# A change to a kernel

A Trainium2 kernel in raw Bass. Each change is traced through the code before it is run; then its result is given, and at the end why.

## The inputs

The reference program's inputs, by name, type and shape:

~~~text
x: float32 [32, 64, 512]
ctx_4096: float32 [32, 64, 512]
pos_BxS2: int32 [32, 64]
mask_BxSxS2_ik0: int32 [32, 64, 64]
L0_xattn_Wq: float32 [512, 4096]
L0_xattn_Wk: float32 [512, 1024]
L0_xattn_Wv: float32 [512, 1024]
L0_xattn_Wo: float32 [4096, 512]
L0_ffn_kernel: float32 [512, 512]
L0_ffn_bias: float32 [512]
~~~

## The kernel

This version passes the check below. Parts that the changes do not touch are left out, as marked.

~~~python
from contextlib import ExitStack
import numpy as np
import concourse.bass as bass
from concourse import mybir
F32 = mybir.dt.float32
F32R = mybir.dt.float32r
BF16 = mybir.dt.bfloat16
FP16 = mybir.dt.float16
I32 = mybir.dt.int32
U32 = mybir.dt.uint32
U8 = mybir.dt.uint8
ALU = mybir.AluOpType
ACT = mybir.ActivationFunctionType
AX = mybir.AxisListType
HALVES = 2
GROUPS = 8
CHUNKS = 2
STEPS = HALVES * GROUPS * CHUNKS
PAIRS = 4 * STEPS
HALF = 8 * GROUPS
RING = 2
WO_RING = 6
PROJ = 3
SCALE = float(1.0 / np.sqrt(np.float32(128.0)))
FIRST = -4
END = PAIRS + 13
ROWS = slice(0, 64), slice(64, 128)
X_AT = {-2: 4, -1: 5, 0: 6, 1: 7} | {HALF - 4 + t: 8 + t for t in range(8)}
ROPE_AT = {t: 4 + t for t in range(4)} | {HALF - 4 + t: 8 + t for t in range(8)}
FFN_AT = {HALF + 4 + t: t for t in range(8)} | {PAIRS + 2 + t: 8 + t for t in range(8)}
def is_last(n):
    return n > PAIRS + 1 and n in FFN_AT
def v_tile(n):
    s, t = (n - 3) // 4, (n - 3) % 4
    return (s, t) if 0 <= s < STEPS and (s // 2) % 2 == 0 else None
def v_count(s, t):
    return 4 * (2 * (s // 4) + s % 2) + t + 1
def x_place(T):
    return 16 * (T // 8) + T % 8 // 4, T % 4
def quant_parts(n):
    return [divmod(3 * (n - 10) + r, 17) for r in range(3) if n >= 10 and 3 * (n - 10) + r < 17 * 8]
def weight_stream():
# ... lines 43 to 58 left out
STREAM = weight_stream()
PLACE = {w[1:]: i for i, w in enumerate(STREAM)}
def streamed(n, early):
    return [i for i, w in enumerate(STREAM) if w[0] == n and (w[1] == "o" and w[3] >= 2) == early]
def lo_on_dve(i):
    _, kind, a, _ = STREAM[i]
    return kind == "c" and a < 2 or kind == "v" and a < 2
def lo_count(i):
    return sum(lo_on_dve(j) == lo_on_dve(i) for j in range(i + 1))
def kind_count(i):
    return sum(STREAM[j][1] == STREAM[i][1] for j in range(i + 1))
# ... lines 70 to 90 left out
BANKS = bank_uses()
BANK = {use: i % PROJ for i, use in enumerate(BANKS)}
BEFORE = {use: BANKS[i - PROJ] if i >= PROJ else None for i, use in enumerate(BANKS)}
def tiles(s):
    return [8 * (s // 16) + 4 * (s % 2) + t for t in range(4)]
def build(nc, x, ctxT, pos, mask, wq, wk, wv, wo, fkT, fbias, table, eye, out):
    ctx = ExitStack()
    with ctx:
        def sb(name, shape, dt):
            return ctx.enter_context(nc.sbuf_tensor(name, shape, dt))
        def pb(name, shape):
            return ctx.enter_context(nc.psum_tensor(name, shape, F32))
        def sem(name):
            return ctx.enter_context(nc.semaphore(name))
        XH, XL = sb("XH", [128, 4, 1024], F32R), sb("XL", [128, 4, 1024], F32R)
        CH, CL = sb("CH", [128, 4, 1024], F32R), sb("CL", [128, 4, 1024], F32R)
        acc = sb("acc", [128, 8, 512], F32)
        COS, SIN = sb("COS", [128, 1024], F32), sb("SIN", [128, 1024], F32)
        qT = sb("qT", [128, 2, 8, 4, 64], F32)
        kT = sb("kT", [128, 2, 512], F32)
        VS, PS = sb("VS", [128, 2, 8, 256], F32R), sb("PS", [128, 2, 256], F32R)
        QH, QL = sb("QH", [128, 4, 4, 128], F32R), sb("QL", [128, 4, 4, 128], F32R)
        KH, KL = sb("KH", [128, 4, 128], F32R), sb("KL", [128, 4, 128], F32R)
        UH, UL = sb("UH", [128, 4, 256], F32R), sb("UL", [128, 4, 256], F32R)
        OH, OL = sb("OH", [128, WO_RING, 512], F32R), sb("OL", [128, WO_RING, 512], F32R)
        raw = sb("raw", [128, RING, 512], F32)
        rawx, rawm = sb("rawx", [128, 512], F32), sb("rawm", [128, 512], F32)
        AH, AL = sb("AH", [128, 2, 4, 128], F32R), sb("AL", [128, 2, 4, 128], F32R)
        t2 = sb("t2", [128, 512], F32)
        PL = sb("PL", [128, 2, 256], F32R)
        sm = sb("sm", [128, 2, 256], F32)
        ident = sb("ident", [128, 128], F32)
        mk = sb("mk", [128, 8, 128], U8)
        W4 = sb("W4", [128, 4, 512], BF16)
        F = sb("F", [128, 1024], FP16)
        FH, FL = (F[:, 512 * i:512 * i + 512].rearrange("p (k t) -> p k t", k=4) for i in range(2))
        tiny = sb("tiny", [128, 76], F32)
        st6, mv0, ve0, rs0 = tiny[:, 0:6], tiny[:, 6:8], tiny[:, 8:9], tiny[:, 9:10]
        mhalf, neg = tiny[:, 10:11], tiny[:, 11:12]
        nmx, rsum, rinv = tiny[:, 12:16], tiny[:, 16:20], tiny[:, 20:24]
        idx = tiny[:, 28:44]
        amax, pw = tiny[:, 44:60], tiny[:, 60:76]
        proj = pb("proj", [128, PROJ, 512])
        pS = pb("pS", [128, 512])
        pT = pb("pT", [128, 512])
        pV = pb("pV", [128, 2, 512])
        pO = pb("pO", [128, 512])
        d_pos, d_eye, d_fk = sem("d_pos"), sem("d_eye"), sem("d_fk")
        d_x = [sem(f"d_x{j}") for j in range(8)]
        d_out = [sem(f"d_out{j}") for j in range(8)]
        d_raw = [sem(f"d_raw{j}") for j in range(RING)]
        d_rawx, d_rawm = sem("d_rawx"), sem("d_rawm")
        d_cs = [sem(f"d_cs{j}") for j in range(8)]
        e_xt, e_ct, e_qp, e_kp, e_vp = sem("e_xt"), sem("e_ct"), sem("e_qp"), sem("e_kp"), sem("e_vp")
        e_qk, e_pt, e_pv, e_op = sem("e_qk"), sem("e_pt"), sem("e_pv"), sem("e_op")
        e_ft, e_fm, e_wt = sem("e_ft"), sem("e_fm"), sem("e_wt")
        a_hi, a_xh, a_cs, a_sc, a_ex = sem("a_hi"), sem("a_xh"), sem("a_cs"), sem("a_sc"), sem("a_ex")
        a_ph, a_px, a_ah, a_vh, a_fh, a_w4 = (sem("a_ph"), sem("a_px"), sem("a_ah"), sem("a_vh"), sem("a_fh"),
                                              sem("a_w4"))
        v_const, v_idx, v_stat, v_xn, v_fn = sem("v_const"), sem("v_idx"), sem("v_stat"), sem("v_xn"), sem("v_fn")
        v_lo, v_xl, v_qc, v_qs, v_kc, v_ks = sem("v_lo"), sem("v_xl"), sem("v_qc"), sem("v_qs"), sem("v_kc"), sem("v_ks")
        v_sm, v_mx, v_ri, v_pn, v_pl, v_al = sem("v_sm"), sem("v_mx"), sem("v_ri"), sem("v_pn"), sem("v_pl"), sem("v_al")
        v_vl, v_ac, v_mk, v_fl, v_fa, v_q = sem("v_vl"), sem("v_ac"), sem("v_mk"), sem("v_fl"), sem("v_fa"), sem("v_q")
        g_lo, g_qr, g_kr, g_rs, g_fb = sem("g_lo"), sem("g_qr"), sem("g_kr"), sem("g_rs"), sem("g_fb")
        def freed(use):
            kind, i = use
            return {"x": (v_xl, i + 1), "q": (v_qs, i + 1), "k": (v_ks, i + 1), "v": (v_vl, i + 1),
                    "f": (v_fl, i + 1), "m": (v_fa, i + 1), "w": (a_w4, i + 1)}[kind]
        def lo_made(i):
            return (v_lo if lo_on_dve(i) else g_lo), lo_count(i)
        def weight(kind, a, b):
            k4 = lambda r: r.rearrange("p (k d) -> p k d", k=4)
            g = a % GROUPS
            if kind == "q":
                return QH[:, b], QL[:, b], wq[4 * g + b], k4
            if kind == "k":
                return KH[:, :, :], KL[:, :, :], wk[g], k4
            if kind == "v":
                c = slice(128 * (a % 2), 128 * (a % 2) + 128)
                return UH[:, :, c], UL[:, :, c], wv[g], k4
            if kind == "o":
                r = (4 * a + b) % WO_RING
                return OH[:, r], OL[:, r], wo[4 * g + b], lambda v: v
            c = slice(512 * (a % 2) + 128 * b, 512 * (a % 2) + 128 * b + 128)
            return CH[:, :, c], CL[:, :, c], ctxT[8 * (a // 16) + 4 * (a % 2) + b], k4
        def x_norm(T):
            if T < 4:
                return qT[:, 0].rearrange("p a h t -> p (a h t)")[:, 512 * T:512 * T + 512]
            if T < 6:
                return qT[:, 1].rearrange("p a h t -> p (a h t)")[:, 512 * T - 1024:512 * T - 512]
            return rawx[:, :]
        def x_source(T):
            return acc[:, T, :] if T < 8 else rawx[:, :]
        def cs_rows(T):
            if T < 2:
                return sm[:, T]
            if T < 4:
                return t2[:, 256 * T - 512:256 * T - 256]
            if T < 8:
                return qT[:, 1].rearrange("p a h t -> p (a h t)")[:, 256 * T - 1024:256 * T - 768]
            return F[:, 512 * (T % 2):512 * (T % 2) + 512].bitcast(F32)
        def cs_turned(T):
            where = (pS, pT, pO, pV[:, 0])[T] if T < 4 else pS
            return where[:, 256:512].rearrange("p (k t) -> p k t", k=2)
        def ln_place(T):
            if T is not None and T < 4:
                return amax[:, 2 * T:2 * T + 2], amax[:, 8 + T:9 + T], amax[:, 12 + T:13 + T]
            return mv0, ve0, rs0
        ln_order = [("x", T) for T in range(4)]
        for n in range(FIRST, END):
            if n in X_AT:
                ln_order.append(("x", X_AT[n]))
            if n in FFN_AT:
                ln_order.append(("f", FFN_AT[n]))
        LN = {use: i for i, use in enumerate(ln_order)}
# ... lines 206 to 212 left out
        RAWM = {use: i for i, use in enumerate(rawm_order)}
        RAWM_LOADED, filled = {}, 0
        for use in rawm_order:
            filled += 32 if use[0] == "mask" else 16
            RAWM_LOADED[use] = filled
        def rawm_freed(use):
            i = RAWM[use]
            if not i:
                return None
            kind, j = rawm_order[i - 1]
            return {"mask": (v_mk, j + 1), "fk": (v_q, 20 * j + 20), "bias": (g_fb, j + 1)}[kind]
        def mask_at(n):
            return n - 1 if 0 <= n - 1 < 8 else n - (HALF - 2) + 8 if 0 <= n - (HALF - 2) < 8 else None
        block = ctx.enter_context(nc.Block())
        @block.sync
        def _(sp):
            def load_stream(n, early):
                for i in streamed(n, early):
                    _, kind, a, b = STREAM[i]
                    _, _, src, view = weight(kind, a, b)
                    if i >= RING:
                        s, v = lo_made(i - RING)
                        sp.wait_ge(s, v)
                    sp.dma_start(view(raw[:, i % RING, :]), src).then_inc(d_raw[i % RING], 16)
            def load_bias(f):
                s, v = rawm_freed(("bias", f))
                sp.wait_ge(s, v)
                sp.dma_start(rawm[:, :], fbias).then_inc(d_rawm, 16)
            def store(f):
                sp.wait_ge(v_fa, f + 1)
                sp.dma_start(out[f], acc[:, f % 8, :]).then_inc(d_out[f % 8], 16)
            sp.dma_start(idx.bitcast(I32), pos).then_inc(d_pos, 16)
            sp.dma_start(acc[:, 0, :], x[0]).then_inc(d_x[0], 16)
            sp.dma_start(ident[:, :], eye).then_inc(d_eye, 16)
# ... lines 247 to 249 left out
            for n in range(FIRST, END):
                if is_last(n):
                    load_bias(FFN_AT[n])
                if n in X_AT and X_AT[n] >= 8:
                    T = X_AT[n]
# ... lines 255 to 263 left out
                if m is not None:
# ... lines 265 to 267 left out
                    for i in range(2):
                        sp.dma_start(rawm[64 * i:64 * i + 64, 0:128].rearrange("q (b k) -> q b k", b=2).bitcast(I32),
                                     mask[2 * m:2 * m + 2].rearrange("b q k -> q b k")).then_inc(d_rawm, 16)
                for i, c in quant_parts(n):
                    rows = fkT[i // 2][:, 256 * (i % 2):256 * (i % 2) + 256]
                    if c == 0:
                        if i:
                            sp.wait_ge(v_q, 20 * i)
                        sp.dma_start(F[:, 0:512].bitcast(F32), rows).then_inc(d_fk, 16)
                    if c == 13:
                        s, v = rawm_freed(("fk", i))
                        sp.wait_ge(s, v)
                        sp.dma_start(rawm[:, 0:256], rows).then_inc(d_rawm, 16)
                if n - 1 in FFN_AT and n - 1 < PAIRS:
                    store(FFN_AT[n - 1])
# ... lines 283 to 292 left out
        def _(pe):
            def three(dst, left, right):
                last = len(left) - 1
                for k, ((lh, ll), (rh, rl)) in enumerate(zip(left, right)):
                    pe.matmul(dst, lh, rh, start=k == 0, stop=False)
                    pe.matmul(dst, lh, rl, start=False, stop=False)
                    made = pe.matmul(dst, ll, rh, start=False, stop=k == last)
                return made
            def bank(use):
                before = BEFORE[use]
                if before:
                    s, v = freed(before)
                    pe.wait_ge(s, v)
                return BANK[use]
            def turn(b, src, n):
                for k in range(n):
                    made = pe.transpose(proj[:, b, 128 * k:128 * k + 128], src[:, 128 * k:128 * k + 128], ident[:, :])
                return made
            def turn_x(T):
                b = bank(("x", T))
                pe.wait_ge(v_xn, T + 1)
                turn(b, x_norm(T), 4).then_inc(e_xt, 1)
            def turn_f(f):
                b = bank(("f", f))
                pe.wait_ge(v_fn, f + 1)
                turn(b, rawx, 4).then_inc(e_ft, 1)
            def turn_rope(T):
                v = cs_turned(T)
                pe.wait_ge(d_cs[T % 8], 16 * (T // 8) + 16)
                if T in ROPE_AT.values():
                    n = next(n for n in ROPE_AT if ROPE_AT[n] == T)
                    if n - 5 >= 0:
                        pe.wait_ge(a_sc, n - 4)
                    pe.wait_ge(a_cs, 2 * T)
                for k in range(2):
                    made = pe.transpose(v[:, k], cs_rows(T)[:, 128 * k:128 * k + 128], ident[:, :])
                made.then_inc(e_ct, 1)
            def ffn(f):
                b = bank(("m", f))
                pe.wait_ge(v_fl, f + 1)
                if f == 0:
                    pe.wait_ge(a_w4, 8)
                for k in range(4):
                    pe.matmul(proj[:, b, :], FH[:, k], W4[:, k], start=k == 0, stop=False)
                    made = pe.matmul(proj[:, b, :], FL[:, k], W4[:, k], start=False, stop=k == 3)
                made.then_inc(e_fm, 1)
            def project_q(n):
                s, h = n // 4, n % 4
                b = bank(("q", n))
                c = slice(512 * (s % 2), 512 * (s % 2) + 512)
                pe.wait_ge(*lo_made(PLACE["q", s // 2, h]))
                if h == 0 and s % 16 < 2:
                    pe.wait_ge(v_xl, tiles(s)[3] + 1)
                three(proj[:, b, :], [(QH[:, h, k], QL[:, h, k]) for k in range(4)],
                      [(XH[:, k, c], XL[:, k, c]) for k in range(4)]).then_inc(e_qp, 1)
            def project_k(s):
                b = bank(("k", s))
                c = slice(512 * (s % 2), 512 * (s % 2) + 512)
                pe.wait_ge(*lo_made(PLACE["k", s // 2, 0]))
                if s % 16 < 2:
                    for t in range(4):
                        pe.wait_ge(*lo_made(PLACE["c", s, t]))
                three(proj[:, b, :], [(KH[:, k], KL[:, k]) for k in range(4)],
                      [(CH[:, k, c], CL[:, k, c]) for k in range(4)]).then_inc(e_kp, 1)
            def project_v(s, t):
                j = 4 * (s % 2) + t
                c = slice(128 * j, 128 * j + 128)
                b = bank(("v", v_count(s, t) - 1))
                for G in (s // 2, s // 2 + 1):
                    pe.wait_ge(*lo_made(PLACE["v", G, 0]))
                pe.wait_ge(*lo_made(PLACE["c", s - s % 16 + s % 2, t]))
                three(proj[:, b, 0:256], [(CH[:, k, c], CL[:, k, c]) for k in range(4)],
                      [(UH[:, k, :], UL[:, k, :]) for k in range(4)]).then_inc(e_vp, 1)
            def scores(m):
                s, p = m // 4, m % 4
                pe.wait_ge(g_qr, 4 * s + 4)
                pe.wait_ge(g_kr, s + 1)
                if m:
                    pe.wait_ge(a_sc, m)
                if m + 4 in ROPE_AT:
                    pe.wait_ge(a_cs, 2 * ROPE_AT[m + 4] + 2)
                for hp in range(2):
                    for b in range(2):
                        made = pe.matmul(pS[:, 128 * hp + 64 * b:128 * hp + 64 * b + 64],
                                         qT[:, s % 2, 2 * p + b, 2 * hp:2 * hp + 2, :].rearrange("p h t -> p (h t)"),
                                         kT[:, s % 2, 128 * p + 64 * b:128 * p + 64 * b + 64], start=True, stop=True)
                made.then_inc(e_qk, 1)
            def turn_p(m):
                pe.wait_ge(v_pn, m + 1)
                if m:
                    pe.wait_ge(v_pl, 2 * m)
                for hp in range(2):
                    made = pe.transpose(pT[:, 128 * hp:128 * hp + 128], sm[:, m % 2, 128 * hp:128 * hp + 128],
                                        ident[:, :])
                made.then_inc(e_pt, 1)
            def values(m):
                s, p = m // 4, m % 4
                G = s // 2
                j = 4 * (s % 2) + p
                c = slice(128 * (G % 2), 128 * (G % 2) + 128)
                pe.wait_ge(v_pl, 2 * m + 2)
                if not m:
                    pe.wait_ge(v_const, 4)
                pe.wait_ge(a_px, 2 * m + 2)
                pe.wait_ge(v_vl, v_count(s - 2 * (G % 2), p))
                if m:
                    pe.wait_ge(v_al, m)
                for b in range(2):
                    pe.matmul(pV[:, b, 0:256], VS[:, b, j, c], PS[:, b, :], start=True, stop=False)
                    made = pe.matmul(pV[:, b, 0:256], VS[:, b, j, c], PL[:, b, :], start=False, stop=True)
                made.then_inc(e_pv, 1)
            def project_o(m):
                G = m // 8
                rs = [(4 * G + h) % WO_RING for h in range(4)]
                pe.wait_ge(v_al, m + 1)
                if m:
                    pe.wait_ge(v_ac, m)
                if m % 8:
                    three(pO[:, :], [(AH[:, m % 2, h], AL[:, m % 2, h]) for h in range(4)],
                          [(OH[:, r], OL[:, r]) for r in rs]).then_inc(e_op, 1)
                    return
                for h in range(4):
                    pe.wait_ge(a_hi, PLACE["o", G, h] + 1)
                    for a in (AH, AL):
                        pe.matmul(pO[:, :], a[:, m % 2, h], OH[:, rs[h]], start=h == 0 and a is AH, stop=False)
                for h in range(4):
                    pe.wait_ge(*lo_made(PLACE["o", G, h]))
                    made = pe.matmul(pO[:, :], AH[:, m % 2, h], OL[:, rs[h]], start=False, stop=h == 3)
                made.then_inc(e_op, 1)
            pe.wait_ge(d_eye, 16)
            for T in range(4):
# ... lines 424 to 426 left out
            for n in range(FIRST, END):
# ... lines 428 to 446 left out
                for i, c in quant_parts(n):
                    if c == 16:
                        b = bank(("w", i))
                        pe.wait_ge(v_q, 20 * i + 20)
                        turn(b, F[:, 512:1024].bitcast(F32), 2).then_inc(e_wt, 1)
                if n - 1 in FFN_AT and n - 1 < PAIRS:
                    ffn(FFN_AT[n - 1])
# ... lines 454 to 462 left out
        def _(act):
            def high(n, early):
                for i in streamed(n, early):
                    _, kind, a, b = STREAM[i]
                    hi, _, _, view = weight(kind, a, b)
                    act.wait_ge(d_raw[i % RING], 16 * (i // RING) + 16)
                    if kind == "q" and a:
                        act.wait_ge(e_qp, 4 * (2 * a - 1) + b + 1)
                    if kind == "k" and a:
                        act.wait_ge(e_kp, 2 * a)
                    if kind == "v" and a - a % 2:
                        act.wait_ge(e_vp, v_count(2 * (a - a % 2) - 3, 3))
                    if kind == "o" and 4 * a + b >= WO_RING:
                        act.wait_ge(e_op, 8 * ((4 * a + b - WO_RING) // 4) + 8)
                    if kind == "c" and a >= 16:
                        act.wait_ge(e_kp, a - 1)
                        act.wait_ge(e_vp, v_count(a - 4, 3))
                    act.copy(hi, view(raw[:, i % RING, :])).then_inc(a_hi, 1)
            def x_high(T):
                s, _ = x_place(T)
                c = slice(128 * (T % 8), 128 * (T % 8) + 128)
                act.wait_ge(e_xt, T + 1)
                if s >= 16:
                    act.wait_ge(e_qp, 4 * (s - 2) + 4)
                act.copy(XH[:, :, c], proj[:, BANK["x", T], :].rearrange("p (k t) -> p k t", k=4)).then_inc(a_xh, 1)
            def f_high(f):
                act.wait_ge(e_ft, f + 1)
                if f:
                    act.wait_ge(e_fm, f)
                else:
                    act.wait_ge(e_ct, 16)
                act.copy(FH[:, :, :], proj[:, BANK["f", f], :].rearrange("p (k t) -> p k t", k=4)).then_inc(a_fh, 1)
            def rope(T):
                s, _ = x_place(T)
                c = slice(128 * (T % 8), 128 * (T % 8) + 128)
                act.wait_ge(e_ct, T + 1)
                if s >= 16:
                    act.wait_ge(v_qs, 4 * (s - 2) + 4)
                    act.wait_ge(v_ks, s - 1)
                act.copy(COS[:, c], cs_turned(T)[:, 0, :]).then_inc(a_cs, 1)
                act.copy(SIN[:, c], cs_turned(T)[:, 1, :]).then_inc(a_cs, 1)
            for T in range(4):
                x_high(T)
                if T == 0:
                    high(FIRST - 1, False)
            for T in range(4):
                rope(T)
            for n in range(FIRST, END):
                m = n - 5
                high(n, True)
                if 0 <= m < PAIRS:
                    act.wait_ge(e_qk, m + 1)
                    if m >= 2:
                        act.wait_ge(e_pt, m - 1)
                    act.mul(sm[:, m % 2, :], pS[:, 0:256], SCALE).then_inc(a_sc, 1)
                if 0 <= m - 1 < PAIRS:
                    act.wait_ge(e_pt, m)
                    if m - 1:
                        act.wait_ge(e_pv, m - 1)
                    for i in range(2):
                        act.copy(PS[ROWS[i], i, :], pT[ROWS[i], 0:256]).then_inc(a_ph, 1)
                    for i in range(2):
                        act.wait_ge(a_ph, 2 * (m - 1) + i + 1)
                        act.copy(PS[ROWS[1 - i], i, :], PS[ROWS[i], i, :].bitcast(F32)).then_inc(a_px, 1)
                if 0 <= m - 2 < PAIRS:
                    act.wait_ge(e_pv, m - 1)
                    if m - 2 >= 2:
                        act.wait_ge(e_op, m - 3)
                    act.copy(AH[:, m % 2].rearrange("p h (b t) -> p b h t", b=2),
                             pV[:, :, 0:256].rearrange("p b (h t) -> p b h t", h=4)).then_inc(a_ah, 1)
                if 0 <= m < PAIRS:
                    v4 = sm[:, m % 2, :].rearrange("p (a k) -> p a k", a=4)
                    act.wait_ge(v_mx, m + 1)
                    if m:
                        act.wait_ge(v_ri, m)
                    for a in range(4):
                        made = act.activation(v4[:, a], v4[:, a], ACT.Exp, bias=nmx[:, a:a + 1],
                                              accum_out=rsum[:, a:a + 1])
                    made.then_inc(a_ex, 1)
                if is_last(n):
                    f_high(FFN_AT[n])
                high(n, False)
                if n in ROPE_AT:
                    rope(ROPE_AT[n])
                if v_tile(n):
                    s, t = v_tile(n)
                    v = v_count(s, t)
                    b = BANK["v", v - 1]
                    act.wait_ge(e_vp, v)
                    if s >= 2:
                        act.wait_ge(e_pv, 4 * (s - 2) + t + 1)
                    for i in range(2):
                        act.copy(VS[ROWS[i], i, 4 * (s % 2) + t, :], proj[ROWS[i], b, 0:256]).then_inc(a_vh, 1)
                for i, c in quant_parts(n):
                    if c == 16:
                        d = slice(128 * (i // 2), 128 * (i // 2) + 128)
                        act.wait_ge(e_wt, i + 1)
                        act.copy(W4[:, 2 * (i % 2):2 * (i % 2) + 2, d],
                                 proj[:, BANK["w", i], 0:256].rearrange("p (k t) -> p k t", k=2)).then_inc(a_w4, 1)
                if n in X_AT:
                    x_high(X_AT[n])
                if n in FFN_AT and not is_last(n):
                    f_high(FFN_AT[n])
        @block.vector
        def _(dve):
            def statistics(kind, i):
                at = LN[kind, i]
                mv, ve, _ = ln_place(i if kind == "x" else None)
                src, factor = (x_source(i), 1.0) if kind == "x" else (acc[:, i % 8, :], 1024.0)
                if kind == "x":
                    if i < 8:
                        dve.wait_ge(d_x[i], 16)
                    else:
                        dve.wait_ge(d_rawx, 16 * (i - 7))
                else:
                    dve.wait_ge(v_ac, HALF * (i // 8) + 56 + i % 8 + 1)
                dve.bn_stats(st6, src).then_inc(v_stat, 1)
                dve.wait_ge(v_stat, 3 * at + 1)
                dve.bn_aggr(mv, st6).then_inc(v_stat, 1)
                dve.wait_ge(v_stat, 3 * at + 2)
                dve.tensor_scalar(ve, mv[:, 1:2], 1e-5, 1.0 / factor ** 2, ALU.add, ALU.mult).then_inc(v_stat, 1)
            def normalise(kind, i):
# ... lines 585 to 587 left out
                if kind == "x":
                    if i == 7:
                        dve.wait_ge(e_xt, 7)
                    dve.tensor_scalar(x_norm(i), x_source(i), mv[:, 0:1], rs, ALU.subtract, ALU.mult).then_inc(v_xn, 1)
                    return
                if i % 8 == 0:
                    dve.wait_ge(e_xt, 16)
                if i:
                    dve.wait_ge(e_ft, i)
                dve.tensor_scalar(rawx[:, :], acc[:, i % 8, :], mv[:, 0:1], rs, ALU.subtract, ALU.mult).then_inc(v_fn, 1)
            def x_low(T):
                c = slice(128 * (T % 8), 128 * (T % 8) + 128)
                dve.wait_ge(a_xh, T + 1)
                dve.tensor_tensor(XL[:, :, c], proj[:, BANK["x", T], :].rearrange("p (k t) -> p k t", k=4),
                                  XH[:, :, c].bitcast(F32), ALU.subtract).then_inc(v_xl, 1)
            def f_low(f):
                dve.wait_ge(a_fh, f + 1)
                dve.tensor_tensor(FL[:, :, :], proj[:, BANK["f", f], :].rearrange("p (k t) -> p k t", k=4),
                                  FH[:, :, :], ALU.subtract).then_inc(v_fl, 1)
            def ffn_add(f):
                dve.wait_ge(e_fm, f + 1)
                dve.wait_ge(g_fb, f + 1)
                dve.tensor_tensor(acc[:, f % 8, :], proj[:, BANK["m", f], :], acc[:, f % 8, :],
                                  ALU.add).then_inc(v_fa, 1)
            def rotate(b, dst, j0, c_made, s_made, t2_freed):
                c = slice(512 * j0, 512 * j0 + 512)
                src = proj[:, b, :]
                dve.tensor_tensor(dst, src.rearrange("p (a t) -> p a t", t=64),
                                  COS[:, c].rearrange("p (a t) -> p a t", t=64), ALU.mult).then_inc(c_made, 1)
                if t2_freed:
                    dve.wait_ge(*t2_freed)
                dve.tensor_tensor(t2[0:64, :], src[64:128], SIN[64:128, c], ALU.mult)
                dve.tensor_tensor(t2[64:128, :], src[0:64], SIN[0:64, c], ALU.mult).then_inc(s_made, 1)
            A, B = (F[:, 512 * i:512 * i + 512].bitcast(F32) for i in range(2))
            A3, B3 = (a.rearrange("p (b k) -> p b k", k=32) for a in (A, B))
            AI = A.bitcast(I32)
            g, p = amax[:, 0:8], pw[:, 0:8]
            gi, pi = g.bitcast(I32), p.bitcast(I32)
            def each(a):
                return a.unsqueeze(2).broadcast_to([128, 8, 32])
            def quantise(i, step):
                if step:
                    dve.wait_ge(v_q, 20 * i + step)
                if step == 0:
                    dve.wait_ge(d_fk, 16 * i + 16)
                    return dve.tensor_reduce(g, A3, AX.X, ALU.max, apply_absolute_value=True)
                if step == 1:
                    return dve.tensor_scalar(g, g, 1e-30, None, ALU.max)
                if step == 2:
                    return dve.tensor_scalar(pi, gi, 0x7F800000, None, ALU.bitwise_and)
                if step == 3:
                    return dve.scalar_tensor_tensor(g, p, 1.5, g, ALU.mult, ALU.is_lt)
                if step == 4:
                    return dve.tensor_scalar(g, g, 0.25, 0.25, ALU.mult, ALU.add)
                if step == 5:
                    return dve.tensor_tensor(p, p, g, ALU.mult)
                if step == 6:
                    return dve.tensor_scalar(gi, pi, -1.0, float(0x7F000000), ALU.mult, ALU.add)
                if step == 7:
                    return dve.tensor_tensor(A3, A3, each(g), ALU.mult)
                if step == 8:
                    return dve.tensor_scalar(AI, AI, 0x7FFFFFFF, None, ALU.bitwise_and)
                if step == 9:
                    if i:
                        dve.wait_ge(e_wt, i)
                    return dve.tensor_scalar(B, A, 5.0, 2.0, ALU.is_gt, ALU.mult)
                if step in (10, 11):
                    return dve.scalar_tensor_tensor(B, A, (3.5, 2.5)[step - 10], B, ALU.is_gt, ALU.add)
                if step == 12:
                    return dve.tensor_scalar(B, B, 2.0, None, ALU.mult)
                if step in (13, 14, 15, 16):
                    return dve.scalar_tensor_tensor(B, A, (1.75, 1.25, 0.75, 0.25)[step - 13], B, ALU.is_gt, ALU.add)
                if step == 17:
                    return dve.tensor_scalar(p, p, 0.5 / 1024.0, None, ALU.mult)
                if step == 18:
                    return dve.tensor_tensor(A3, B3, each(p), ALU.mult)
                dve.wait_ge(d_rawm, RAWM_LOADED["fk", i])
                return dve.scalar_tensor_tensor(B.bitcast(U32), rawm[:, 0:256].bitcast(U32), 0x80000000,
                                                A.bitcast(U32), ALU.bitwise_and, ALU.bitwise_or)
            PART = [range(0, 1), range(1, 5), range(5, 9)] + [range(k, k + 1) for k in range(9, 20)]
            dve.memset(mhalf, -0.5).then_inc(v_const, 1)
            dve.memset(neg, -1.0e9).then_inc(v_const, 1)
            for i in range(2):
                dve.memset(PL[ROWS[1 - i], i, :].bitcast(F32), 0.0).then_inc(v_const, 1)
            dve.wait_ge(d_pos, 16)
            dve.tensor_copy(amax, idx.bitcast(I32)).then_inc(v_idx, 1)
            dve.wait_ge(v_idx, 1)
            dve.tensor_scalar(pw, amax, 0.0, 512.0, ALU.is_lt, ALU.mult).then_inc(v_idx, 1)
# ... lines 676 to 687 left out
            for n in range(FIRST, END):
# ... lines 689 to 692 left out
                if 0 <= n - 9 < PAIRS:
                    o = n - 9
                    j = o % 8
                    dve.wait_ge(e_op, o + 1)
                    if o % HALF < 8:
                        dve.wait_ge(d_x[j], 16 * (o // HALF) + 16)
                    dve.tensor_tensor(acc[:, j, :], pO[:, :], acc[:, j, :], ALU.add).then_inc(v_ac, 1)
                if n in X_AT:
                    statistics("x", X_AT[n])
                if n in FFN_AT and not is_last(n):
                    statistics("f", FFN_AT[n])
                if 0 <= n < PAIRS:
                    s, h = n // 4, n % 4
                    dve.wait_ge(e_qp, n + 1)
                    if s >= 2:
                        dve.wait_ge(e_qk, 4 * (s - 2) + 4)
                    if h == 0 and s % 16 < 2:
                        dve.wait_ge(a_cs, 2 * tiles(s)[3] + 2)
                    if s == 0:
                        dve.wait_ge(e_xt, 4)
                    if s == 1:
# ... lines 714 to 718 left out
                if 0 <= m < PAIRS:
# ... lines 720 to 722 left out
                    if m % HALF < 8:
                        dve.wait_ge(v_mk, 8 * (m // HALF) + j + 1)
                    if not m:
                        dve.wait_ge(v_const, 4)
# ... lines 727 to 730 left out
                    dve.tensor_reduce(nmx, v.rearrange("p (a k) -> p a k", a=4), AX.X, ALU.max,
                                      negate=True).then_inc(v_mx, 1)
                if n in X_AT:
                    normalise("x", X_AT[n])
                if n in FFN_AT and not is_last(n):
                    normalise("f", FFN_AT[n])
                if 0 <= m - 1 < PAIRS:
                    for i in range(2):
                        dve.wait_ge(a_ph, 2 * (m - 1) + i + 1)
                        dve.tensor_tensor(PL[ROWS[i], i, :], pT[ROWS[i], 0:256], PS[ROWS[i], i, :].bitcast(F32),
                                          ALU.subtract).then_inc(v_pl, 1)
                if 0 <= m - 2 < PAIRS:
                    dve.wait_ge(a_ah, m - 1)
                    dve.tensor_tensor(AL[:, m % 2].rearrange("p h (b t) -> p b h t", b=2),
                                      pV[:, :, 0:256].rearrange("p b (h t) -> p b h t", h=4),
                                      AH[:, m % 2].rearrange("p h (b t) -> p b h t", b=2).bitcast(F32),
                                      ALU.subtract).then_inc(v_al, 1)
                if 0 <= m < PAIRS:
                    v4 = sm[:, m % 2, :].rearrange("p (a k) -> p a k", a=4)
                    dve.wait_ge(a_ex, m + 1)
                    dve.reciprocal(rinv, rsum).then_inc(v_ri, 1)
                    dve.wait_ge(v_ri, m + 1)
                    dve.tensor_tensor(v4, v4, rinv.unsqueeze(2).broadcast_to([128, 4, 64]), ALU.mult).then_inc(v_pn, 1)
                if n - 1 > PAIRS and n - 1 in FFN_AT:
                    ffn_add(FFN_AT[n - 1])
                if is_last(n):
                    f_low(FFN_AT[n])
                for i in streamed(n, False):
                    if lo_on_dve(i):
                        _, kind, a, b = STREAM[i]
                        hi, lo, _, view = weight(kind, a, b)
                        dve.wait_ge(a_hi, i + 1)
                        dve.tensor_tensor(lo, view(raw[:, i % RING, :]), hi.bitcast(F32),
                                          ALU.subtract).then_inc(v_lo, 1)
                k = mask_at(n)
                if k is not None:
                    dve.wait_ge(d_rawm, RAWM_LOADED["mask", k])
                    dve.tensor_scalar(mk[:, k % 8, :], rawm[:, 0:128].bitcast(I32), 0.0, None,
                                      ALU.is_equal).then_inc(v_mk, 1)
                if 0 <= n < PAIRS and n % 4 == 1:
                    s = n // 4
                    dve.wait_ge(e_kp, s + 1)
                    if s >= 2:
                        dve.wait_ge(e_qk, 4 * (s - 2) + 4)
                    rotate(BANK["k", s], kT[:, s % 2, :].rearrange("p (a t) -> p a t", t=64), s % 2, v_kc, v_ks,
                           (g_qr, n + 1))
                if v_tile(n):
                    s, t = v_tile(n)
                    v = v_count(s, t)
                    b = BANK["v", v - 1]
                    dve.wait_ge(a_vh, 2 * v)
                    for i in range(2):
                        made = dve.tensor_tensor(VS[ROWS[1 - i], i, 4 * (s % 2) + t, :], proj[ROWS[i], b, 0:256],
                                                 VS[ROWS[i], i, 4 * (s % 2) + t, :].bitcast(F32), ALU.subtract)
                    made.then_inc(v_vl, 1)
                for i, c in quant_parts(n):
                    for step in PART[c] if c < 14 else ():
                        quantise(i, step).then_inc(v_q, 1)
                if n - 1 in FFN_AT and n - 1 < PAIRS:
                    ffn_add(FFN_AT[n - 1])
                if n in X_AT:
                    x_low(X_AT[n])
                if n in FFN_AT and not is_last(n):
                    f_low(FFN_AT[n])
        @block.gpsimd
        def _(pool):
            def inverse(kind, i):
                at = LN[kind, i]
                _, ve, rs = ln_place(i if kind == "x" else None)
                pool.wait_ge(v_stat, 3 * at + 3)
                if not at:
                    pool.wait_ge(v_const, 1)
                pool.tensor_tensor(rs, ve, mhalf, ALU.pow).then_inc(g_rs, 1)
            def low(n, early):
                for i in streamed(n, early):
                    if not lo_on_dve(i):
                        _, kind, a, b = STREAM[i]
                        hi, lo, _, view = weight(kind, a, b)
                        pool.wait_ge(a_hi, i + 1)
                        pool.tensor_tensor(lo, view(raw[:, i % RING, :]), hi.bitcast(F32),
                                           ALU.subtract).then_inc(g_lo, 1)
            def gather(T):
                if T == 0:
                    pool.wait_ge(v_idx, 5)
                if T == 8:
                    pool.wait_ge(e_wt, 8)
                if T >= 10:
                    pool.wait_ge(e_ct, T - 1)
                pool.indirect_dma_start(
                    out=cs_rows(T), out_offset=None, in_=table,
                    in_offset=bass.IndirectOffsetOnAxis(ap=idx[:, T:T + 1].bitcast(U32), axis=0)
                ).then_inc(d_cs[T % 8], 16)
            def add_bias(f):
                pool.wait_ge(v_fn, f + 1)
                pool.wait_ge(d_rawm, RAWM_LOADED["bias", f])
                pool.tensor_tensor(acc[:, f % 8, :], acc[:, f % 8, :], rawm[:, :], ALU.add).then_inc(g_fb, 1)
            def add_turned(dst, c_made, s_made, count, made):
                pool.wait_ge(c_made, count)
                pool.wait_ge(s_made, count)
                pool.tensor_tensor(dst, dst, t2[:, :].rearrange("p (a t) -> p a t", t=64), ALU.add).then_inc(made, 1)
            for T in range(4):
                gather(T)
                inverse("x", T)
            low(FIRST - 1, False)
            for n in range(FIRST, END):
                if is_last(n):
                    inverse("f", FFN_AT[n])
                    add_bias(FFN_AT[n])
                if n in X_AT:
                    inverse("x", X_AT[n])
                if n in FFN_AT and not is_last(n):
                    inverse("f", FFN_AT[n])
                low(n, True)
                if 0 <= n < PAIRS:
                    add_turned(qT[:, n // 4 % 2, :, n % 4, :], v_qc, v_qs, n + 1, g_qr)
                if n in FFN_AT and not is_last(n):
                    add_bias(FFN_AT[n])
                low(n, False)
                if n < 0:
                    gather(n + 8)
                if n == HALF - 5:
                    gather(8)
                    gather(9)
                if n in ROPE_AT and 8 <= ROPE_AT[n] < 14:
                    gather(ROPE_AT[n] + 2)
                if 0 <= n < PAIRS and n % 4 == 1:
                    s = n // 4
                    add_turned(kT[:, s % 2, :].rearrange("p (a t) -> p a t", t=64), v_kc, v_ks, s + 1, g_kr)
def rope_table():
    inv = (np.float32(1.0) / np.float32(10000.0) ** (np.arange(0, 128, 2, dtype=np.float32) / np.float32(128)))
    f = np.arange(512, dtype=np.float32)[:, None] * inv.astype(np.float32)[None, :]
    c, s = np.cos(f), np.sin(f)
    return np.ascontiguousarray(np.concatenate([c, c, s, -s], axis=1).astype(np.float32))
def kernel(x, ctx_4096, pos_BxS2, mask_BxSxS2_ik0, L0_xattn_Wq, L0_xattn_Wk, L0_xattn_Wv, L0_xattn_Wo,
# ... lines 865 to 884 left out
    aps = [nc.dram_tensor(n, a.shape, mybir.dt.from_np(a.dtype), kind="ExternalInput").ap() for n, a in arrays.items()]
    out = nc.dram_tensor("out", (16, 128, 512), F32, kind="ExternalOutput").ap()
# ... lines 887 to 890 left out
~~~

## The check

Each version is built for the chip and then run in the instruction-level simulator with its race detector on. The run must end, and the outputs must be finite and agree with the reference within bounds. A version can fail by a data race, a semaphore race, a deadlock, NaN or inf, wrong values, a read of memory that it has not written, or a refusal by the build. The simulator fills memory that was never written with NaN and refuses most reads of bytes that still belong to an earlier tile. The race detector takes semaphore waits and drains, with what follows from them, as order. Queue order serves between TensorE's matmuls and transposes, except in the row-tile case below; on another engine it does not order a compute instruction's write after an earlier compute instruction's read, whatever the distance. It also counts as data races, when nothing orders them, two engines on one PSUM bank and 32-partition quadrant, reads included; two matmuls from different row tiles of one tiling mode into one bank and quadrant; and two Pool instructions in which different Q7 cores both read or both write the same 16 partitions, the cores being counted from each operand's start partition. A wait on an engine's compute instruction covers its earlier compute instructions. Most reads of SBUF or PSUM bytes last written under another tensor's name are refused, padding included.

## Change 1, to the kernel above

~~~diff
--- before.py
+++ after.py
@@ -20,12 +20,12 @@
 HALF = 8 * GROUPS
 RING = 2
 WO_RING = 6
-PROJ = 3
+PROJ = 4
 SCALE = float(1.0 / np.sqrt(np.float32(128.0)))
 FIRST = -4
 END = PAIRS + 13
 ROWS = slice(0, 64), slice(64, 128)
-X_AT = {-2: 4, -1: 5, 0: 6, 1: 7} | {HALF - 4 + t: 8 + t for t in range(8)}
+X_AT = {-2: 4, -1: 5, 0: 6, 1: 7} | {HALF - 5 + t: 8 + t for t in range(8)}
 ROPE_AT = {t: 4 + t for t in range(4)} | {HALF - 4 + t: 8 + t for t in range(8)}
 FFN_AT = {HALF + 4 + t: t for t in range(8)} | {PAIRS + 2 + t: 8 + t for t in range(8)}
 def is_last(n):
@@ -133,7 +133,7 @@
         proj = pb("proj", [128, PROJ, 512])
         pS = pb("pS", [128, 512])
         pT = pb("pT", [128, 512])
-        pV = pb("pV", [128, 2, 512])
+        pV = pb("pV", [128, 2, 256])
         pO = pb("pO", [128, 512])
         d_pos, d_eye, d_fk = sem("d_pos"), sem("d_eye"), sem("d_fk")
         d_x = [sem(f"d_x{j}") for j in range(8)]
@@ -190,7 +190,7 @@
                 return qT[:, 1].rearrange("p a h t -> p (a h t)")[:, 256 * T - 1024:256 * T - 768]
             return F[:, 512 * (T % 2):512 * (T % 2) + 512].bitcast(F32)
         def cs_turned(T):
-            where = (pS, pT, pO, pV[:, 0])[T] if T < 4 else pS
+            where = (pS, pT, pO, pV.rearrange("p b t -> p (b t)"))[T] if T < 4 else pS
             return where[:, 256:512].rearrange("p (k t) -> p k t", k=2)
         def ln_place(T):
             if T is not None and T < 4:
@@ -398,8 +398,8 @@
                 if m:
                     pe.wait_ge(v_al, m)
                 for b in range(2):
-                    pe.matmul(pV[:, b, 0:256], VS[:, b, j, c], PS[:, b, :], start=True, stop=False)
-                    made = pe.matmul(pV[:, b, 0:256], VS[:, b, j, c], PL[:, b, :], start=False, stop=True)
+                    pe.matmul(pV[:, b], VS[:, b, j, c], PS[:, b, :], start=True, stop=False)
+                    made = pe.matmul(pV[:, b], VS[:, b, j, c], PL[:, b, :], start=False, stop=True)
                 made.then_inc(e_pv, 1)
             def project_o(m):
                 G = m // 8
@@ -501,6 +501,15 @@
                     act.wait_ge(v_ks, s - 1)
                 act.copy(COS[:, c], cs_turned(T)[:, 0, :]).then_inc(a_cs, 1)
                 act.copy(SIN[:, c], cs_turned(T)[:, 1, :]).then_inc(a_cs, 1)
+            def v_high(n):
+                s, t = v_tile(n)
+                v = v_count(s, t)
+                b = BANK["v", v - 1]
+                act.wait_ge(e_vp, v)
+                if s >= 2:
+                    act.wait_ge(e_pv, 4 * (s - 2) + t + 1)
+                for i in range(2):
+                    act.copy(VS[ROWS[i], i, 4 * (s % 2) + t, :], proj[ROWS[i], b, 0:256]).then_inc(a_vh, 1)
             for T in range(4):
                 x_high(T)
                 if T == 0:
@@ -510,6 +519,19 @@
             for n in range(FIRST, END):
                 m = n - 5
                 high(n, True)
+                if v_tile(n - 1):
+                    v_high(n - 1)
+                for i, c in quant_parts(n - 1):
+                    if c == 16:
+                        d = slice(128 * (i // 2), 128 * (i // 2) + 128)
+                        act.wait_ge(e_wt, i + 1)
+                        act.copy(W4[:, 2 * (i % 2):2 * (i % 2) + 2, d],
+                                 proj[:, BANK["w", i], 0:256].rearrange("p (k t) -> p k t", k=2)).then_inc(a_w4, 1)
+                if n - 1 in X_AT:
+                    x_high(X_AT[n - 1])
+                if n - 1 in FFN_AT and not is_last(n - 1):
+                    f_high(FFN_AT[n - 1])
+                high(n, False)
                 if 0 <= m < PAIRS:
                     act.wait_ge(e_qk, m + 1)
                     if m >= 2:
@@ -524,12 +546,6 @@
                     for i in range(2):
                         act.wait_ge(a_ph, 2 * (m - 1) + i + 1)
                         act.copy(PS[ROWS[1 - i], i, :], PS[ROWS[i], i, :].bitcast(F32)).then_inc(a_px, 1)
-                if 0 <= m - 2 < PAIRS:
-                    act.wait_ge(e_pv, m - 1)
-                    if m - 2 >= 2:
-                        act.wait_ge(e_op, m - 3)
-                    act.copy(AH[:, m % 2].rearrange("p h (b t) -> p b h t", b=2),
-                             pV[:, :, 0:256].rearrange("p b (h t) -> p b h t", h=4)).then_inc(a_ah, 1)
                 if 0 <= m < PAIRS:
                     v4 = sm[:, m % 2, :].rearrange("p (a k) -> p a k", a=4)
                     act.wait_ge(v_mx, m + 1)
@@ -539,30 +555,16 @@
                         made = act.activation(v4[:, a], v4[:, a], ACT.Exp, bias=nmx[:, a:a + 1],
                                               accum_out=rsum[:, a:a + 1])
                     made.then_inc(a_ex, 1)
+                if 0 <= m - 2 < PAIRS:
+                    act.wait_ge(e_pv, m - 1)
+                    if m - 2 >= 2:
+                        act.wait_ge(e_op, m - 3)
+                    act.copy(AH[:, m % 2].rearrange("p h (b t) -> p b h t", b=2),
+                             pV[:, :, :].rearrange("p b (h t) -> p b h t", h=4)).then_inc(a_ah, 1)
                 if is_last(n):
                     f_high(FFN_AT[n])
-                high(n, False)
                 if n in ROPE_AT:
                     rope(ROPE_AT[n])
-                if v_tile(n):
-                    s, t = v_tile(n)
-                    v = v_count(s, t)
-                    b = BANK["v", v - 1]
-                    act.wait_ge(e_vp, v)
-                    if s >= 2:
-                        act.wait_ge(e_pv, 4 * (s - 2) + t + 1)
-                    for i in range(2):
-                        act.copy(VS[ROWS[i], i, 4 * (s % 2) + t, :], proj[ROWS[i], b, 0:256]).then_inc(a_vh, 1)
-                for i, c in quant_parts(n):
-                    if c == 16:
-                        d = slice(128 * (i // 2), 128 * (i // 2) + 128)
-                        act.wait_ge(e_wt, i + 1)
-                        act.copy(W4[:, 2 * (i % 2):2 * (i % 2) + 2, d],
-                                 proj[:, BANK["w", i], 0:256].rearrange("p (k t) -> p k t", k=2)).then_inc(a_w4, 1)
-                if n in X_AT:
-                    x_high(X_AT[n])
-                if n in FFN_AT and not is_last(n):
-                    f_high(FFN_AT[n])
         @block.vector
         def _(dve):
             def statistics(kind, i):
@@ -701,6 +703,34 @@
                     statistics("x", X_AT[n])
                 if n in FFN_AT and not is_last(n):
                     statistics("f", FFN_AT[n])
+                if v_tile(n - 1):
+                    s, t = v_tile(n - 1)
+                    v = v_count(s, t)
+                    b = BANK["v", v - 1]
+                    dve.wait_ge(a_vh, 2 * v)
+                    for i in range(2):
+                        made = dve.tensor_tensor(VS[ROWS[1 - i], i, 4 * (s % 2) + t, :], proj[ROWS[i], b, 0:256],
+                                                 VS[ROWS[i], i, 4 * (s % 2) + t, :].bitcast(F32), ALU.subtract)
+                    made.then_inc(v_vl, 1)
+                if n - 1 in X_AT:
+                    x_low(X_AT[n - 1])
+                if n - 1 in FFN_AT and not is_last(n - 1):
+                    f_low(FFN_AT[n - 1])
+                for i in streamed(n, False):
+                    if lo_on_dve(i):
+                        _, kind, a, b = STREAM[i]
+                        hi, lo, _, view = weight(kind, a, b)
+                        dve.wait_ge(a_hi, i + 1)
+                        dve.tensor_tensor(lo, view(raw[:, i % RING, :]), hi.bitcast(F32),
+                                          ALU.subtract).then_inc(v_lo, 1)
+                k = mask_at(n)
+                if k is not None:
+                    dve.wait_ge(d_rawm, RAWM_LOADED["mask", k])
+                    dve.tensor_scalar(mk[:, k % 8, :], rawm[:, 0:128].bitcast(I32), 0.0, None,
+                                      ALU.is_equal).then_inc(v_mk, 1)
+                for i, c in quant_parts(n):
+                    for step in PART[c] if c < 14 else ():
+                        quantise(i, step).then_inc(v_q, 1)
                 if 0 <= n < PAIRS:
                     s, h = n // 4, n % 4
                     dve.wait_ge(e_qp, n + 1)
@@ -739,34 +769,22 @@
                         dve.wait_ge(a_ph, 2 * (m - 1) + i + 1)
                         dve.tensor_tensor(PL[ROWS[i], i, :], pT[ROWS[i], 0:256], PS[ROWS[i], i, :].bitcast(F32),
                                           ALU.subtract).then_inc(v_pl, 1)
-                if 0 <= m - 2 < PAIRS:
-                    dve.wait_ge(a_ah, m - 1)
-                    dve.tensor_tensor(AL[:, m % 2].rearrange("p h (b t) -> p b h t", b=2),
-                                      pV[:, :, 0:256].rearrange("p b (h t) -> p b h t", h=4),
-                                      AH[:, m % 2].rearrange("p h (b t) -> p b h t", b=2).bitcast(F32),
-                                      ALU.subtract).then_inc(v_al, 1)
                 if 0 <= m < PAIRS:
                     v4 = sm[:, m % 2, :].rearrange("p (a k) -> p a k", a=4)
                     dve.wait_ge(a_ex, m + 1)
                     dve.reciprocal(rinv, rsum).then_inc(v_ri, 1)
                     dve.wait_ge(v_ri, m + 1)
                     dve.tensor_tensor(v4, v4, rinv.unsqueeze(2).broadcast_to([128, 4, 64]), ALU.mult).then_inc(v_pn, 1)
-                if n - 1 > PAIRS and n - 1 in FFN_AT:
+                if 0 <= m - 2 < PAIRS:
+                    dve.wait_ge(a_ah, m - 1)
+                    dve.tensor_tensor(AL[:, m % 2].rearrange("p h (b t) -> p b h t", b=2),
+                                      pV[:, :, :].rearrange("p b (h t) -> p b h t", h=4),
+                                      AH[:, m % 2].rearrange("p h (b t) -> p b h t", b=2).bitcast(F32),
+                                      ALU.subtract).then_inc(v_al, 1)
+                if n - 1 in FFN_AT:
                     ffn_add(FFN_AT[n - 1])
                 if is_last(n):
                     f_low(FFN_AT[n])
-                for i in streamed(n, False):
-                    if lo_on_dve(i):
-                        _, kind, a, b = STREAM[i]
-                        hi, lo, _, view = weight(kind, a, b)
-                        dve.wait_ge(a_hi, i + 1)
-                        dve.tensor_tensor(lo, view(raw[:, i % RING, :]), hi.bitcast(F32),
-                                          ALU.subtract).then_inc(v_lo, 1)
-                k = mask_at(n)
-                if k is not None:
-                    dve.wait_ge(d_rawm, RAWM_LOADED["mask", k])
-                    dve.tensor_scalar(mk[:, k % 8, :], rawm[:, 0:128].bitcast(I32), 0.0, None,
-                                      ALU.is_equal).then_inc(v_mk, 1)
                 if 0 <= n < PAIRS and n % 4 == 1:
                     s = n // 4
                     dve.wait_ge(e_kp, s + 1)
@@ -774,24 +792,6 @@
                         dve.wait_ge(e_qk, 4 * (s - 2) + 4)
                     rotate(BANK["k", s], kT[:, s % 2, :].rearrange("p (a t) -> p a t", t=64), s % 2, v_kc, v_ks,
                            (g_qr, n + 1))
-                if v_tile(n):
-                    s, t = v_tile(n)
-                    v = v_count(s, t)
-                    b = BANK["v", v - 1]
-                    dve.wait_ge(a_vh, 2 * v)
-                    for i in range(2):
-                        made = dve.tensor_tensor(VS[ROWS[1 - i], i, 4 * (s % 2) + t, :], proj[ROWS[i], b, 0:256],
-                                                 VS[ROWS[i], i, 4 * (s % 2) + t, :].bitcast(F32), ALU.subtract)
-                    made.then_inc(v_vl, 1)
-                for i, c in quant_parts(n):
-                    for step in PART[c] if c < 14 else ():
-                        quantise(i, step).then_inc(v_q, 1)
-                if n - 1 in FFN_AT and n - 1 < PAIRS:
-                    ffn_add(FFN_AT[n - 1])
-                if n in X_AT:
-                    x_low(X_AT[n])
-                if n in FFN_AT and not is_last(n):
-                    f_low(FFN_AT[n])
         @block.gpsimd
         def _(pool):
             def inverse(kind, i):
@@ -841,11 +841,11 @@
                 if n in FFN_AT and not is_last(n):
                     inverse("f", FFN_AT[n])
                 low(n, True)
+                low(n, False)
                 if 0 <= n < PAIRS:
                     add_turned(qT[:, n // 4 % 2, :, n % 4, :], v_qc, v_qs, n + 1, g_qr)
                 if n in FFN_AT and not is_last(n):
                     add_bias(FFN_AT[n])
-                low(n, False)
                 if n < 0:
                     gather(n + 8)
                 if n == HALF - 5:
~~~

### Trace

1. Hunks in diff order.
 - `PROJ` 3→4: `proj` gets a fourth bank, and `BANK` and `BEFORE` are computed modulo 4. `X_AT` for tiles 8..15 moves from n=60..67 to 59..66.
 - `pV` shrinks from `[128,2,512]` to `[128,2,256]`; `cs_turned(3)` flattens it; `values` writes `pV[:, b]`.
 - ScalarE: `v_high`, the W4 copy, `x_high` and `f_high` (not last) run one iteration later, near the top. `high(n, False)` moves ahead of the scores copy, and the AH copy goes behind Exp.
 - VectorE: the v, x and f lows run one iteration later, before `rotate`. Weight lows, mask and `quantise` move ahead of `rotate`. AL goes behind the normalised P. The two `ffn_add` places merge ahead of the k rotation.
 - Pool: `low(n, False)` moves ahead of `add_turned`.

2. PSUM space. proj takes 4 banks; pS, pT and pO take 1 each. pV is 2·256·4 = 2048 bytes, one bank. The sum is 8 banks of 2 KiB, exactly the 8 the Trainium skill gives in its PSUM page. It fits.

3. Do two groups in one pV bank lose data? For b=0 the order is `start=True, stop=False`, then the PL matmul with `stop=True`; only then does b=1 start. The b=1 start clears bits over the bank but not data, and group b=0 is already finished, so its sums stay. Group b=1 sets and uses its own bits. Columns are 0..255 and 256..511. Values are right.

4. pV bank conflicts. ScalarE reads after `e_pv`, VectorE after `a_ah`, and TensorE rewrites after `pe.wait_ge(v_al, m)`. No pair overlaps. `cs_turned(3)` uses flat columns 256:512 of the same bank. `scores(0)` needs `g_qr`, hence `rotate` of q(0), which waited `a_cs` ≥ 8, so both rope reads of T=3 are finished before any `values`. The flattening gives 512 columns, so the slice is in bounds.

5. Boundaries of the delayed blocks. ScalarE n=-4: `v_tile(-5)` has s=-2, None. n=-1 takes `x_high(4)`; n=2 takes `x_high(7)`. Middle: X_AT[62]=11, so `x_high(11)` and `x_low(11)` run at 63. The last v tile is s=29, t=3 at n=122, handled at 123. The last quant part is n=55, W4 copy at 56. The last non-final f is n=75, handled at 76. END=141 covers them all.

6. Is x ready in time? s=1, q(4) needs v_xl ≥ 8, made at n=2. s=16, q(64) needs tiles(16)[3]+1=12, made at n=63. s=17, q(68) needs 16; X_AT[66]=15, made at n=67. In reverse, `x_high(8)` at n=60 waits e_qp 60, q(59); `x_high(12)` at n=64 waits e_qp 64, q(63). Those come from earlier iterations, so no cycle.

7. Removed ordering on VectorE: the old `x_low(T-1)` waited `a_xh` before `statistics(T)` rewrote mv0. Can `bn_aggr` for T=5 at n=-1 race with the read of mv0 by `normalise("x", 4)`? `bn_aggr` follows `dve.wait_ge(v_stat, 3 * at + 1)`, an increment of bn_stats(5), which is issued after that normalise. That wait covers earlier VectorE instructions. Pool's rs0 write waits `3 * at + 3`, later still. st6 is covered by the preceding v_stat wait at +2. Closed.

8. Proj bank waits with the later frees. VectorE now frees v(n-1) and x(n-1) before `rotate` of q(n). `statistics(T)` for T≥9 needs a rawx load and thus probably turn_x(T-1). Its bank's predecessor lies four uses back. In an iteration with q, v and x that is v(n-2) or older, whose low ran in VectorE iteration n-1. The exact list in `bank_uses` is left out. m(n-1) in iteration 69 would be bad if k(17) were exactly four uses earlier, because `ffn_add` now precedes the k rotation. The printed tail has w, then `ffn`; the remaining order is unseen and proves no fault.

9. `high(n, False)` ahead of the scores copy. Does a wait need later ScalarE work of the same iteration? q weight a,b waits for q(8a-4+b), four pairs before its use; k waits for k(2a-1), also one step early; o with b<2 waits e_op 8(a-1). There is slack, although `weight_stream` is left out. The raw ring of 2 needs lows: VectorE lows precede `rotate`, and Pool's `low(n, False)` now precedes `add_turned(n)`, which would otherwise wait for that `rotate`. The moves match each other.

10. Could SP hold a weight load behind `store(FFN_AT[n - 1])`, which needs `v_fa` from the end of the VectorE iteration? ScalarE would then stop before Exp. The calls of `load_stream` are left out, so nothing shown makes this happen.

11. Mask moved before `normalise`. At n=69, mask 15 waits for its rawm load. If bias 0 (n=68) precedes it, the wait is g_fb=1, which needs v_fn=1 from VectorE 68: satisfied. Only a bias(69) ahead of mask(69) would close a cycle; `rawm_order` is left out. Overwriting mk[0] at n=62 follows its read by m=56 at n=61, with `a_ex` ≥ 57 between, which followed `v_mx`. Ordered.

12. AH after Exp, AL after reciprocal. Exp(m) needs `v_mx`, the scores and q(n), none of which needs AH(m-2) from this iteration. `values(m-2)` needs v_al m-2, from the preceding iteration. AH keeps its `e_op` m-3 wait, and AL inherits it by `a_ah`. rinv(m) overwrites after `a_ex` m+1, which followed `v_mx`, issued after the previous multiply. No race appears.

13. VS, W4, F. `v_high` keeps `e_pv` 4(s-2)+t+1; its consumer waits `v_vl`. FH waits `e_fm` f, or e_ct 16 for f=0; rope 15 is at n=67 and f_high(0) at n=69. FL follows a_fh. `ffn_add` still waits e_fm and g_fb. `quantise` keeps v_q, d_fk, d_rawm and e_wt; its A reload waits v_q 20i.

14. Weighing. No printed line yields a race or wrong data. The riskiest new access is the mv0 rewrite without the old `a_xh` wait, closed by `dve.wait_ge(v_stat, 3 * at + 1)`. The remaining risk is a deadlock through unseen SP or bank order. The forecast is that the version passes.

Verdict before the run: it passes the check (chance of passing: 77 in 100).

### Result

The version failed with a data race.

~~~text
PsumBankConflict: PSUM bank conflict (core 0): PE WRITE(pS) and the earlier Activation READ(pS) both use PSUM bank 4, partitions 0-31, and nothing orders them: the earlier instruction is Activation instruction #39 and engine PE is only synchronized with Activation instructions through #37.
Prior Instruction I-8758 : ACT TensorCopy out=[dt.float32@SIN_set+896:[[1024, 128], [1, 128]]] in=[dt.float32@pS_set+384:[[512, 128], [1, 128]]]  update:S[a_cs]++1
Current Instruction I-807 :  PE Matmult wait:S[g_kr]>=1 out=[dt.float32@pS_set:[[512, 128], [1, 64]]] in=[dt.float32@kT_set:[[1024, 128], [1, 64]], dt.float32@qT_set:[[4096, 128], [1, 128]]] start_tensor_calc=True stop_tensor_calc=True tile_size=(128, 128) tile_position=(0, 0) 
~~~

## Trying a fix

The PE write is `scores(0)`: it waits `g_kr` >= 1 and starts at offset 0 of pS, kT and qT. Activation #39 writes SIN from column 896 = 128·7, so it is the second copy of `rope(7)`, made at n=3; #37 lies before both of its copies. `scores(m)` waits `a_cs` only if `m + 4 in ROPE_AT`. The first ropes have keys 0..3, so m=0 misses it, and `g_qr` >= 4 brings the `a_cs` >= 8 of q(0) but no wait for 16. Formerly the v(0) copies followed `rope(7)` in iteration 3, and a bank wait likely carried that order to PE. `PROJ = 4` set the fault off. A repair must order `scores(0)` after 16 `a_cs` increments. Waiting there covers all later writes of pS; the second window already waits, up to `scores(63)`.

~~~diff
--- before.py
+++ after.py
@@ -370,4 +370,6 @@
                 if m:
                     pe.wait_ge(a_sc, m)
+                if not m:
+                    pe.wait_ge(a_cs, 2 * ROPE_AT[3] + 2)
                 if m + 4 in ROPE_AT:
                     pe.wait_ge(a_cs, 2 * ROPE_AT[m + 4] + 2)
~~~

`ROPE_AT[3]` is 7, so the wait is for 16, the count after the SIN copy of `rope(7)`. That copy needs only the turn of T=7, which PE issued before `scores(0)`, and nothing on ScalarE between #37 and it needs the scores, so no cycle arises. No space changes. The remaining risk is a second fault hidden behind this early one: an order in the middle or tail that also leaned on the earlier bank frees, or a deadlock around n=69 through left-out lines. Chance of passing: 80 in 100.

The patched version deadlocked.

~~~text
DeadlockException: Deadlock detected!
simulate(): machine quiescent with 14 timeline(s) still parked — deadlock:
  Core 0: DVE waits for SP, SP waits for PL, PL waits for DVE.
  Core 0: DVE is stuck at I-14367 (TensorScalarPtr, kernel.py:731): d_rawm (Sem122) is 592 and must be >= 624. SP I-361 (DMACopy, kernel.py:269) would add 16, but SP is stuck at it; 18 more instructions would add to it.
  Core 0: SP is stuck at I-361 (DMACopy, kernel.py:269): g_fb (Sem181) is 0 and must be >= 1. PL I-16746 (TensorTensor, kernel.py:828) would add 1, but comes 3 instructions after I-16742, where PL is stuck; 15 more instructions would add to it.
[cut]
~~~

### A second try, on top of the first

The first fault is gone; a deadlock that it hid now shows, and the message is cut. DVE wants `d_rawm` >= 624. Eight masks and eight fk loads give 384; six more masks, 32 each, and one bias make 592, so mask 14 is missing, used at n=68. SP holds its load for `g_fb` >= 1, the end of `add_bias(0)`, since the bias fill precedes it in rawm. Pool is three instructions short of that, likely at `add_turned` of q(68), which needs the `rotate` that DVE issues after the mask; `add_bias(0)` also needs `v_fn` from the later `normalise`. The change moved the mask block ahead of both and closed the cycle; step 11 took this `v_fn` for satisfied. The block has to follow both, so it returns to its place before the k rotation; everything else moved stays.

~~~diff
--- before.py
+++ after.py
@@ -726,9 +726,4 @@
                         dve.tensor_tensor(lo, view(raw[:, i % RING, :]), hi.bitcast(F32),
                                           ALU.subtract).then_inc(v_lo, 1)
-                k = mask_at(n)
-                if k is not None:
-                    dve.wait_ge(d_rawm, RAWM_LOADED["mask", k])
-                    dve.tensor_scalar(mk[:, k % 8, :], rawm[:, 0:128].bitcast(I32), 0.0, None,
-                                      ALU.is_equal).then_inc(v_mk, 1)
                 for i, c in quant_parts(n):
                     for step in PART[c] if c < 14 else ():
@@ -788,4 +783,9 @@
                 if is_last(n):
                     f_low(FFN_AT[n])
+                k = mask_at(n)
+                if k is not None:
+                    dve.wait_ge(d_rawm, RAWM_LOADED["mask", k])
+                    dve.tensor_scalar(mk[:, k % 8, :], rawm[:, 0:128].bitcast(I32), 0.0, None,
+                                      ALU.is_equal).then_inc(v_mk, 1)
                 if 0 <= n < PAIRS and n % 4 == 1:
                     s = n // 4
~~~

DVE now issues `rotate` of q(68) and `normalise("f", 0)` before it waits for mask 14, so Pool reaches `add_bias(0)` and SP gets its `g_fb`. Mask 15 at n=69 goes the same way. Each mask still precedes its reader by several iterations and follows the last read of its slot. What remains is a further cycle in the tail: stream loads behind a held SP load, or `ffn_add` ahead of the k rotation if left-out bank order makes PE wait for that rotation. Chance of passing: 76 in 100.

The patched version passed the check.

The run bears out both repairs together: the wait for `a_cs` 16 cures the race, the later mask block cures the deadlock. The patched version was not run on a chip. The fill order before mask 14 was inferred from the count 592 and the message, since `rawm_order` is left out. No run took `PROJ = 4` and the delayed `v_high` apart. "step 11 took this `v_fn` for satisfied" is false for mask 14: step 11 spoke of mask 15 at n=69. Only the mask's earlier place is given up; no run tested a spot just behind `normalise`.

## Why change 1 failed

The Trainium skill's PSUM page lets two engines in one bank and quadrant collide even at disjoint columns; a chip would be harmed whenever the two overlap in time. Before the change, a wait made for another purpose protected the pair, likely one in `bank()`. For the deadlock: a queue may not block on a load whose buffer is freed only by a chain through that queue's own later instructions.

The trace in hindsight. No step followed the order of the accesses to `pS`; step 2 only counted its bank. Step 4 followed only `cs_turned(3)`, in the `pV` bank, and stopped at `a_cs` ≥ 8. It did not ask about T=4..7, which `(pS, pT, pO, ...)[T] if T < 4 else pS` puts in the scores bank. Step 8 looked at the fourth proj bank for cycles and data ready in time, never for orders elsewhere that the three-bank waits had carried.

Running `scores` by hand for m=0 would have shown it: no branch adds a wait on ScalarE, and no `a_cs` wait behind the two Pool counts reaches 16, where rope 7 ends. Other waits take PE further, but by the message only through #37, still short of the copies of rope 7.

Step 11 came close to the second fault. It tested mask 15 at n=69, where the `v_fn` of iteration 68 is indeed already made, and asked about a bias load of iteration 69. Its sentence "Only a bias(69) ahead of mask(69) would close a cycle" is false: the same question one iteration earlier, for mask 14 and bias 0, puts the mask wait ahead of the `normalise` that it needs. `rawm_order` is left out, so the trace could pose that case but not settle it. The deadlocked run showed that it happens.

Step 14 named a deadlock through unseen SP order as the remaining risk, which is the kind that came second, but its "No printed line yields a race or wrong data" is false: the printed `scores` lacks the wait whose absence gave the race that came first.

To carry over. When a ring of PSUM banks grows, its reuse waits reach further back; for each other shared bank, check the first trip's writer against the last prologue reader and require a chain of waits that still orders them at the new depth, or add a direct wait. When a block that waits for a load moves up its queue, test the first trip on which another user shares the load's buffer.
